# A change to a kernel

A Trainium2 kernel in raw Bass for eight cores. Each change is traced through the code before it is run; then its result is given, and at the end why.

## The inputs

From the reference program:

~~~python
kernel_name = 'mk_recurrent_d1_jaxref_1024_42da5b'
def setup_inputs(seed: int = 0):
    np.random.seed(seed)
    _w = jnp.asarray
    def _L0_attn_setup():
        import jax, jax.numpy as jnp
        import numpy as np
        DIM_IN, DIM_OUT, DIM_INNER = (1024, 1024, 512)
        key = jax.random.key(seed)
        k1, k2, k3, k4 = jax.random.split(key, 4)
        x = jax.random.normal(k1, (4, 2048, DIM_IN), dtype=jnp.float32)
        w_qkv = jax.random.uniform(k2, (DIM_INNER * 3, DIM_IN), dtype=jnp.float32, minval=-1.0, maxval=1.0) / np.sqrt(DIM_IN)
        w_out = jax.random.uniform(k3, (DIM_OUT, DIM_INNER), dtype=jnp.float32, minval=-1.0, maxval=1.0) / np.sqrt(DIM_INNER)
        b_out = jax.random.uniform(k4, (DIM_OUT,), dtype=jnp.float32, minval=-1.0, maxval=1.0) / np.sqrt(DIM_INNER)
        return {'x': x, 'w_qkv': w_qkv, 'w_out': w_out, 'b_out': b_out}
    _L0_attn_in = _L0_attn_setup()
    def _L0_ffn_setup():
        import jax, jax.numpy as jnp
        import numpy as np
        DIM = 1024
        HIDDEN = 3072
        SCALE = 1.0 / 127.0
        def _dequant(w_int, dtype):
            return w_int.astype(dtype) * jnp.asarray(SCALE, dtype)
        key = jax.random.key(seed)
        k_x, k_g, k_u, k_d = jax.random.split(key, 4)
        x = jax.random.normal(k_x, (4, 2048, DIM), dtype=jnp.float32)
        w_gate = jax.random.randint(k_g, (HIDDEN, DIM), -127, 128, dtype=jnp.int32)
        w_up = jax.random.randint(k_u, (HIDDEN, DIM), -127, 128, dtype=jnp.int32)
        w_down = jax.random.randint(k_d, (DIM, HIDDEN), -127, 128, dtype=jnp.int32)
        return {'x': x, 'w_gate': w_gate, 'w_up': w_up, 'w_down': w_down}
    _L0_ffn_in = _L0_ffn_setup()
    _d = {
        "L0_attn_x": _L0_attn_in["x"],
        "L0_attn_w_qkv": _L0_attn_in["w_qkv"],
        "L0_attn_w_out": _L0_attn_in["w_out"],
        "L0_attn_b_out": _L0_attn_in["b_out"],
        "L0_ffn_w_gate": _L0_ffn_in["w_gate"],
        "L0_ffn_w_up": _L0_ffn_in["w_up"],
        "L0_ffn_w_down": _L0_ffn_in["w_down"],
    }
    _x0 = _d["L0_attn_x"]
    _d["L0_attn_x"] = jax.random.normal(jax.random.fold_in(jax.random.key(seed), 1), (8, 2048, 1024), dtype=_x0.dtype)
    del _x0
    return _d
~~~

## The kernel

This version passes the check below.

~~~python
import math
import contextlib
import numpy as np
import concourse.bass as bass
import concourse.mybir as mybir
import concourse.bass_utils as _bu
from concourse.bass_utils import run_bass_kernel_spmd
F32 = mybir.dt.float32
FP16 = mybir.dt.float16
I32 = mybir.dt.int32
AF = mybir.ActivationFunctionType
ALU = mybir.AluOpType
AX = mybir.AxisListType
T = 2048
D = 1024
DQ = 512
HID = 3072
NT = T // 128
KD = D // 128
KQ = DQ // 128
EPS = 1e-5
C_ATT = 1.0 / math.sqrt(DQ)
C127 = 1.0 / 127.0
C127SQ = 1.0 / (127.0 * 127.0)
NEG = -1.0e30
SA = 64.0
SP = 16.0
SG = 1.0 / 16.0
SD = 64.0
SH = 1.0 / 512.0
ENGINES = ("sy", "gp", "te", "ve", "se")
A11, A12, A22, S1, S2, S3, S4 = range(7)
LEFT = {1: A11, 2: A12, 3: S4, 4: A22, 5: S1, 6: S2, 7: S3}
B11, B12, B21, B22 = range(4)
T1, T2, T3, N4 = range(4)
RIGHT = {1: ("b", B11), 2: ("b", B21), 3: ("b", B22), 4: ("t", N4),
         5: ("t", T1), 6: ("t", T2), 7: ("t", T3)}
NTB = 4
NCELL = 6
CELL_STEPS = [("g", 1), ("g", 6), ("g", 5), ("u", 1), ("u", 6), ("u", 5), ("g", 2),
              ("g", 3), ("g", 7), ("u", 2), ("u", 3), ("u", 7), ("g", 4), ("u", 4)]
DOWN_STEPS = [1, 6, 5, 7, 3, 4, 2]
NSLOT = NCELL * len(CELL_STEPS) + NCELL * len(DOWN_STEPS)
NGRP = NSLOT // 2
RING = 11
class Queues:
    def __init__(self):
        self.ops = {e: [] for e in ENGINES}
        self.cnt = {}
        self.seen = {e: {} for e in ENGINES}
    def sem(self, name):
        self.cnt[name] = 0
    def wait(self, eng, *toks):
        for tok in toks:
            if tok is None:
                continue
            sem, val = tok
            assert 0 < val <= self.cnt[sem], (eng, tok, self.cnt[sem])
            if self.seen[eng].get(sem, 0) < val:
                self.seen[eng][sem] = val
                self.ops[eng].append(("w", sem, val))
    def op(self, eng, fn, inc=True):
        sem = {"te": "pe", "ve": "ve", "se": "se", "gp": "gp"}[eng]
        self.ops[eng].append(("c", fn, sem if inc else None, 1))
        if not inc:
            return None
        self.cnt[sem] += 1
        return (sem, self.cnt[sem])
    def dma(self, eng, out, in_, sem):
        self.ops[eng].append(("c", lambda e: e.dma_start(out=out, in_=in_), sem, 16))
        self.cnt[sem] += 16
        return (sem, self.cnt[sem])
    def flip(self, eng, out, in_, sem):
        self.ops[eng].append(("c", lambda e: e.dma_start_transpose(out=out, in_=in_), sem, 16))
        self.cnt[sem] += 16
        return (sem, self.cnt[sem])
    def tok(self, sem):
        return (sem, self.cnt[sem])
def build_program():
    nc = bass.Bass("TRN2", target_bir_lowering=False)
    x_d = nc.dram_tensor("x", [T, D], F32, kind="ExternalInput")
    wqkvT_d = nc.dram_tensor("wqkvT", [D, 3 * DQ], F32, kind="ExternalInput")
    woutT_d = nc.dram_tensor("woutT", [DQ, D], F32, kind="ExternalInput")
    brow_d = nc.dram_tensor("brow", [1, D], F32, kind="ExternalInput")
    wprep_d = nc.dram_tensor("wprep", [3 * NCELL, 128, 4, 1024], I32, kind="ExternalInput")
    ident_d = nc.dram_tensor("ident", [128, 128], F32, kind="ExternalInput")
    mask_d = nc.dram_tensor("mask", [128, 128], F32, kind="ExternalInput")
    out_d = nc.dram_tensor("out", [T, D], F32, kind="ExternalOutput")
    sscr_d = nc.dram_tensor("sscr", [T, D], F32)
    xs_d = nc.dram_tensor("xs_scr", [8, 128, 2, 7, 4, 128], FP16)
    wst_d = nc.dram_tensor("wst_scr", [128, NSLOT, 1024], FP16)
    off = [16896]
    def place(name, shape, dtype, at=None):
        nbytes = int(np.prod(shape[1:])) * mybir.dt.size(dtype)
        o = off[0] if at is None else at
        o = (o + 31) // 32 * 32
        t = nc.alloc_sbuf_tensor_at(name, list(shape), dtype, offset=o)
        off[0] = max(off[0], o + nbytes)
        assert off[0] <= 229200, (name, off[0])
        return t.ap()
    ident = place("identf", [128, 128], F32)
    maskt = place("maskt", [128, 128], F32)
    bbc_off = (off[0] + 31) // 32 * 32
    b_bc = place("b_bc", [128, D], F32)
    brow = place("brow_s", [1, D], F32, at=bbc_off)
    ones1 = place("ones1", [1, 128], F32)
    st12 = place("st12", [128, 4, 12], F32)
    mv = place("mv", [128, 4, 2], F32)
    stdv = place("stdv", [128, 4], F32)
    inv = place("inv", [128, 4], F32)
    negmi = place("negmi", [128, 4], F32)
    negmax = place("negmax", [128, 1], F32)
    negcm = place("negcm", [128, 1], F32)
    rsum = [place(f"rsum{i}", [128, 1], F32) for i in range(2)]
    invr = [place(f"invr{i}", [128, 1], F32) for i in range(2)]
    epsb = place("epsb", [128, 1], F32)
    warm = place("warm", [128, 1], F32)
    warm_pe = place("warm_pe", [128, 128], FP16)
    base = (off[0] + 31) // 32 * 32
    def at(kb):
        return base + int(kb * 1024)
    xnT = (place("xnT_hi", [128, NT, KD, 128], FP16, at=at(0)),
           place("xnT_lo", [128, NT, KD, 128], FP16, at=at(32)))
    qT = (place("qT_hi", [128, KQ, T], FP16, at=at(64)), place("qT_lo", [128, KQ, T], FP16, at=at(80)))
    kT = (place("kT_hi", [128, KQ, T], FP16, at=at(96)), place("kT_lo", [128, KQ, T], FP16, at=at(112)))
    vtk = (place("v_hi", [128, NT, DQ], FP16, at=at(128)), place("v_lo", [128, NT, DQ], FP16, at=at(144)))
    a_ev = place("a_ev", [128, D], F32, at=at(96))
    a_od = [place(f"a_od{i}", [128, D], F32, at=at(72 + 4 * i)) for i in range(2)]
    sfp = [place(f"s_fp{i}", [128, 4, 512], F32, at=at(104 + 8 * i)) for i in range(2)]
    ssp = [place(f"s_sp{i}", [128, 2, 4, 512], FP16, at=at(o)) for i, o in enumerate((88, 120))]
    wvf = place("wvf", [128, KD, DQ], F32, at=at(128))
    wvh = place("wvh", [128, KD, DQ], FP16, at=at(80))
    wvl = place("wvl", [128, KD, DQ], FP16, at=at(64))
    R3 = 160
    xt = [place("xt0", [128, 2, D], F32, at=at(R3)), place("xt1", [128, 2, D], F32, at=at(R3 + 33))]
    xnsc = place("xnsc", [128, 2, D], F32, at=at(R3 + 8))
    pfull = place("pfull", [128, T], F32, at=at(R3))
    pT = [[place(f"pT_{n}{i}", [128, NT, 128], FP16, at=at(o + 4 * j)) for j, n in enumerate(("hi", "lo"))]
          for i, o in enumerate((R3 + 8, 52))]
    psp = [place(f"p_{n}", [128, T], FP16, at=at(20 + 4 * j)) for j, n in enumerate(("hi", "lo"))]
    wqf = place("wqf", [128, 2, KD, 128], F32, at=at(R3 + 16))
    wqh = place("wqh", [128, 2, KD, 128], FP16, at=at(R3 + 24))
    wql = place("wql", [128, 2, KD, 128], FP16, at=at(R3 + 28))
    wo = [[place(f"wo_{n}{hw}", [128, D], FP16, at=at(R3 + o)) for hw, o in enumerate(os)]
          for n, os in (("hi", (16, 20, 24, 26)), ("lo", (18, 22, 28, 30)))]
    oaT = [(place(f"oaT_hi{i}", [128, KQ, 128], FP16, at=at(R3 + 33 + 2 * i)),
            place(f"oaT_lo{i}", [128, KQ, 128], FP16, at=at(R3 + 34 + 2 * i))) for i in range(2)]
    stl = [place("stl0", [128, D], F32, at=at(R3 + 37)), place("stl1", [128, D], F32, at=at(60))]
    wof = [place(f"wof{i}", [128, D], F32, at=at(o)) for i, o in enumerate((R3 + 8, R3 + 12, R3 + 33, R3 + 37))]
    pb = [place(f"pb{i}", [128, 4, 1024], FP16, at=at(o)) for i, o in enumerate((R3, R3 + 8, 28, 36))]
    tbuf = [place(f"tb{i}", [128, 4, 1024], FP16, at=at(o)) for i, o in enumerate((R3 + 33, 44))]
    xs = place("xs", [128, 2, 2, 7, 4, 128], FP16, at=at(0))
    ring_at = [28 + 4 * i for i in range(9)] + [64, 68]
    ring = [place(f"ring{i}", [128, 2, 1024], FP16, at=at(ring_at[i])) for i in range(RING)]
    fh = place("fh", [128, 7, 512], F32, at=at(72))
    g_s1 = place("g_s1", [128, 512], F32, at=at(86))
    g_s15 = place("g_s15", [128, 512], F32, at=at(88))
    g_u2 = place("g_u2", [128, 512], F32, at=at(90))
    g_c11 = place("g_c11", [128, 512], F32, at=at(92))
    u_s1 = place("u_s1", [128, 512], F32, at=at(94))
    hA = (place("hA_hi", [128, 7, 12, 256], FP16, at=at(96)),
          place("hA_lo", [128, 7, 12, 256], FP16, at=at(138)))
    u_s15 = place("u_s15", [128, 512], F32, at=at(180))
    u_u2 = place("u_u2", [128, 512], F32, at=at(182))
    d_s1 = [place(f"d_s1{i}", [128, 512], F32, at=at(184 + 2 * i)) for i in range(2)]
    d_g = [place(f"d_g{i}", [128, 512], F32, at=at(188 + 2 * i)) for i in range(2)]
    sx = [place(f"sx{i}", [128, 2, 512], F32, at=at(192 + 4 * i)) for i in range(2)]
    d_u2 = [fh[:, 3], fh[:, 4]]
    d_s15 = [fh[:, 5], fh[:, 6]]
    ps = nc.alloc_psum_tensor("ps", [128, 4096], F32).ap()
    psA = ps[:, 0:2048]
    psB = ps[:, 2048:3072]
    psC = ps[:, 3072:4096]
    def bank(b):
        return ps[:, b * 512:(b + 1) * 512]
    k = Queues()
    sems = (["pe", "ve", "se", "gp", "dC", "dC2", "dX0", "dX1", "dX2", "dX3", "dWq0", "dWq1", "dWv0", "dWv1", "dWv2", "dWv3", "dWo", "dS0", "dS1",
             "dP0", "dP1", "dQ0", "dQ1", "dZ0", "dZ1", "dXS", "dXT", "dT0", "dT1", "dG0", "dG1", "dE0", "dE1", "dL0", "dL1"]
            + [f"dO{i}" for i in range(8)]
            + [f"rg{i}" for i in range(RING)])
    for s in sems:
        k.sem(s)
    def copy(eng, out, in_, scale=None):
        if eng == "se":
            if scale is None:
                return k.op("se", lambda e: e.activation(out, in_, AF.Copy))
            return k.op("se", lambda e: e.activation(out, in_, AF.Copy, scale=scale))
        return k.op("ve", lambda e: e.tensor_copy(out, in_))
    def tt(out, a, b, op):
        return k.op("ve", lambda e: e.tensor_tensor(out, a, b, op))
    def gp_tt(out, a, b, op):
        return k.op("gp", lambda e: e.tensor_tensor(out, a, b, op))
    def stt(out, a, sc, b, op0, op1):
        return k.op("ve", lambda e: e.scalar_tensor_tensor(out, a, sc, b, op0, op1))
    def mm(out, lhsT, rhs, start, stop, inc=False, shared=False):
        return k.op("te", lambda e: e.matmul(out, lhsT, rhs, start=start, stop=stop,
                                             skip_group_check=shared), inc=inc)
    def mm_group(out, terms):
        n = len(terms)
        tok = None
        for j, (lhsT, rhs) in enumerate(terms):
            tok = mm(out, lhsT, rhs, j == 0, j == n - 1, inc=(j == n - 1))
        return tok
    def three(a, b):
        return [(a[0], b[0]), (a[0], b[1]), (a[1], b[0])]
    x_r = x_d.ap().rearrange("(i p) d -> i p d", p=128)
    wq_r = wqkvT_d.ap().rearrange("(c p) e -> p c e", p=128)
    NP = NT // 2
    x_tok = {}
    ln_used = {}
    wq_tok = [None] * 8
    wsplit = [None] * 8
    wuse = [None] * 8
    def x_load(z, h):
        eng = "sy"
        if z >= 2:
            eng = "se"
            k.wait("se", ln_used[z - 2, h])
        x_tok[z, h] = k.dma(eng, xt[z % 2][:, h], x_r[z + 8 * h], f"dX{2 * (z % 2) + h}")
    def wq_load(mi):
        eng = "sy" if mi < 2 else "se"
        if mi >= 2:
            k.wait("se", wsplit[mi - 2])
        wq_tok[mi] = k.dma(eng, wqf[:, mi % 2], wq_r[:, :, mi * 128:(mi + 1) * 128], f"dWq{mi % 2}")
    x_load(0, 0)
    x_load(0, 1)
    t_const = k.dma("sy", ident, ident_d.ap(), "dC")
    t_wv = [k.dma("sy", wvf[:, 2 * q:2 * q + 2], wq_r[:, 2 * q:2 * q + 2, 1024:1536], f"dWv{q}") for q in range(4)]
    x_load(1, 0)
    x_load(1, 1)
    k.dma("sy", maskt, mask_d.ap(), "dC2")
    t_rows = k.dma("sy", brow, brow_d.ap(), "dC2")
    t_zero = k.op("ve", lambda e: e.memset(warm_pe, 0.0))
    k.wait("te", t_zero)
    for _ in range(100):
        mm(bank(0)[:, 0:128], warm_pe, warm_pe, True, True, shared=True)
    t_ones = k.op("ve", lambda e: e.memset(ones1, 1.0))
    t_eps = k.op("ve", lambda e: e.memset(epsb, EPS))
    k.wait("se", t_eps)
    k.op("se", lambda e: e.activation(warm, epsb, AF.Sqrt, bias=epsb))
    def w_split(mi):
        k.wait("ve", wq_tok[mi])
        if mi >= 2:
            k.wait("ve", wuse[mi - 2])
        t = k.op("ve", lambda e: e.tensor_scalar_mul(wqh[:, mi % 2], wqf[:, mi % 2], SA))
        k.wait("ve", t)
        wsplit[mi] = stt(wql[:, mi % 2], wqf[:, mi % 2], SA, wqh[:, mi % 2], ALU.mult, ALU.subtract)
    wv_hi = [None] * 4
    wv_ok = [None] * 4
    def wv_round(eng, q):
        c = slice(2 * q, 2 * q + 2)
        k.wait(eng, t_wv[q])
        if eng == "ve":
            wv_hi[q] = k.op("ve", lambda e: e.tensor_scalar_mul(wvh[:, c], wvf[:, c], SA))
        else:
            wv_hi[q] = copy("se", wvh[:, c], wvf[:, c], scale=SA)
    def wv_rest(q):
        c = slice(2 * q, 2 * q + 2)
        k.wait("ve", wv_hi[q], t_wv[q])
        wv_ok[q] = stt(wvl[:, c], wvf[:, c], SA, wvh[:, c], ALU.mult, ALU.subtract)
    ln_std = {}
    ln_inv = {}
    def ln_stats(z, h):
        s = 2 * (z % 2) + h
        src = xt[z % 2][:, h]
        k.wait("ve", x_tok[z, h])
        k.op("ve", lambda e: e.bn_stats(st12[:, s, 0:6], src[:, 0:512]))
        t = k.op("ve", lambda e: e.bn_stats(st12[:, s, 6:12], src[:, 512:1024]))
        k.wait("ve", t)
        t = k.op("ve", lambda e: e.bn_aggr(mv[:, s], st12[:, s]))
        k.wait("se", t)
        if z >= 2:
            k.wait("se", ln_inv[z - 2, h])
        ln_std[z, h] = k.op("se", lambda e: e.activation(stdv[:, s:s + 1], mv[:, s, 1:2], AF.Sqrt, bias=epsb))
    def ln_factors(z, h):
        s = 2 * (z % 2) + h
        k.wait("ve", ln_std[z, h])
        if z >= 2:
            k.wait("ve", ln_used[z - 2, h])
        t = k.op("ve", lambda e: e.reciprocal(inv[:, s:s + 1], stdv[:, s:s + 1]))
        k.wait("ve", t)
        ln_inv[z, h] = k.op("ve", lambda e: e.tensor_scalar(negmi[:, s:s + 1], mv[:, s, 0:1], inv[:, s:s + 1],
                                                            -1.0, ALU.mult, ALU.mult))
    pe_turn = {}
    def ln_apply(z, h):
        s = 2 * (z % 2) + h
        k.wait("se", ln_inv[z, h])
        if z:
            k.wait("se", pe_turn[z - 1, h])
        ln_used[z, h] = k.op("se", lambda e: e.activation(
            xnsc[:, h], xt[z % 2][:, h], AF.Identity, bias=negmi[:, s:s + 1], scale=inv[:, s:s + 1]))
    ps_free = {0: (), 1: ()}
    def turn_rows(z, h):
        pst = (psC, psB)[h]
        k.wait("te", ln_used[z, h], *ps_free[h], t_const)
        for c in range(KD):
            o = pst[:, c * 128:(c + 1) * 128]
            i_ = xnsc[:, h, c * 128:(c + 1) * 128]
            pe_turn[z, h] = k.op("te", lambda e, o=o, i_=i_: e.transpose(o, i_, ident), inc=(c % 4 == 3))
            if c == 3:
                pe_turn[z, h, "first"] = pe_turn[z, h]
    xn_ok = {}
    s_tok = {}
    spill = {}
    s4_ok = {}
    od_ok = {}
    def evac_act(z, h):
        for half in range(2):
            cs = slice(4 * half, 4 * half + 4)
            src = (psC, psB)[h][:, half * 512:(half + 1) * 512].rearrange("p (c n) -> p c n", c=4)
            k.wait("se", pe_turn[z, h] if half else pe_turn[z, h, "first"])
            s_tok[h, half] = copy("se", xnT[0][:, z + 8 * h, cs], src)
    def evac_ve(z, h):
        for half in range(2):
            cs = slice(4 * half, 4 * half + 4)
            src = (psC, psB)[h][:, half * 512:(half + 1) * 512].rearrange("p (c n) -> p c n", c=4)
            k.wait("ve", s_tok[h, half])
            xn_ok[z + 8 * h] = tt(xnT[1][:, z + 8 * h, cs], src, xnT[0][:, z + 8 * h, cs], ALU.subtract)
        ps_free[h] = (xn_ok[z + 8 * h],)
    def keep_odd(z):
        k.wait("se", xn_ok[z + 8], s4_ok.get(z - 2))
        od_ok[z] = copy("se", a_od[z % 2], psB)
        ps_free[1] += (od_ok[z],)
    shi = {}
    slo = {}
    def sums(z):
        k.wait("gp", xn_ok[z], s4_ok.get(z - 1))
        t = gp_tt(a_ev, xnT[0][:, z].rearrange("p c n -> p (c n)"), xnT[1][:, z].rearrange("p c n -> p (c n)"), ALU.add)
        a11, a12 = a_ev[:, 0:512], a_ev[:, 512:1024]
        a21, a22 = a_od[z % 2][:, 0:512], a_od[z % 2][:, 512:1024]
        out = sfp[z % 2]
        k.wait("gp", od_ok[z], shi.get(z - 2), slo.get(z - 2))
        t1 = gp_tt(out[:, 0], a21, a22, ALU.add)
        k.wait("gp", t)
        gp_tt(out[:, 2], a11, a21, ALU.subtract)
        k.wait("gp", t1)
        t2 = gp_tt(out[:, 1], out[:, 0], a11, ALU.subtract)
        k.wait("gp", t2)
        s4_ok[z] = gp_tt(out[:, 3], a12, out[:, 1], ALU.subtract)
    def sums_split(z):
        dst = ssp[z % 2]
        k.wait("se", s4_ok[z], spill.get(z - 2))
        shi[z] = copy("se", dst[:, 0], sfp[z % 2])
        k.wait("gp", shi[z], spill.get(z - 2))
        slo[z] = gp_tt(dst[:, 1], sfp[z % 2], dst[:, 0], ALU.subtract)
        for hl in range(2):
            k.wait("sy", xn_ok[z], xn_ok[z + 8], slo[z])
            k.dma("sy", xs_d.ap()[z, :, hl, 0:2], xnT[hl][:, z].rearrange("p (a c) n -> p a c n", a=2), f"dZ{z % 2}")
            k.dma("sy", xs_d.ap()[z, :, hl, 2], xnT[hl][:, z + 8, 4:8], f"dZ{z % 2}")
            spill[z] = k.dma("sy", xs_d.ap()[z, :, hl, 3:7],
                             dst[:, hl].rearrange("p s (c n) -> p s c n", c=4), f"dZ{z % 2}")
    bank_free = {}
    def v_part(tc, b, quarters):
        k.wait("te", xn_ok[tc], *bank_free.get(b, ()))
        for q in quarters:
            k.wait("te", wv_hi[q])
            for hl, w in ((0, wvh), (1, wvh), (0, wvl)):
                if w is wvl:
                    k.wait("te", wv_ok[q])
                for kc in (2 * q, 2 * q + 1):
                    fin = kc == KD - 1 and w is wvl
                    t = mm(bank(b), xnT[hl][:, tc, kc], w[:, kc], kc == 0 and hl == 0 and w is wvh, fin, inc=fin)
        return t
    def evac_hi(b, t, dst, before=()):
        k.wait("se", t, *before)
        return copy("se", dst[0], bank(b))
    def evac_lo(b, t_hi, dst):
        k.wait("ve", t_hi)
        t = tt(dst[1], bank(b), dst[0], ALU.subtract)
        bank_free[b] = (t,)
        return t
    ln_stats(0, 0)
    ln_factors(0, 0)
    ln_apply(0, 0)
    turn_rows(0, 0)
    ln_stats(0, 1)
    ln_factors(0, 1)
    wv_round("ve", 0)
    evac_act(0, 0)
    ln_apply(0, 1)
    evac_ve(0, 0)
    wv_rest(0)
    v_part(0, 2, (0,))
    turn_rows(0, 1)
    wv_round("ve", 1)
    evac_act(0, 1)
    wv_round("se", 2)
    wv_rest(1)
    v_part(0, 2, (1,))
    evac_ve(0, 1)
    v_part(8, 3, (0, 1))
    wv_round("se", 3)
    wv_rest(2)
    keep_odd(0)
    x_load(2, 0)
    x_load(2, 1)
    ln_stats(1, 0)
    wv_rest(3)
    ln_factors(1, 0)
    ln_apply(1, 0)
    x_load(3, 0)
    ln_stats(1, 1)
    ln_factors(1, 1)
    k.wait("gp", wv_ok[3])
    sums(0)
    def v_evac(z, h, b, t):
        dst = [vtk[hl][:, z + 8 * h] for hl in range(2)]
        evac_lo(b, evac_hi(b, t, dst), dst)
    vt = [v_part(0, 2, (2, 3)), None]
    turn_rows(1, 0)
    vt[1] = v_part(8, 3, (2, 3))
    evac_act(1, 0)
    ln_apply(1, 1)
    turn_rows(1, 1)
    x_load(3, 1)
    ln_stats(2, 0)
    evac_ve(1, 0)
    ln_factors(2, 0)
    v_evac(0, 0, 2, vt[0])
    ln_stats(2, 1)
    evac_act(1, 1)
    evac_ve(1, 1)
    ln_apply(2, 0)
    x_load(4, 0)
    ln_factors(2, 1)
    v_evac(0, 1, 3, vt[1])
    ln_apply(2, 1)
    x_load(4, 1)
    def catch_up():
        keep_odd(1)
        sums(1)
        for h in range(2):
            ln_stats(3, h)
        sums_split(0)
        for h in range(2):
            ln_factors(3, h)
        wq_load(0)
        wq_load(1)
    for z in range(2, NP + 1):
        last = z == NP
        for h in range(2):
            b = 2 * (z % 2) + h
            t = v_part(z - 1 + 8 * h, b, range(4))
            if not last:
                turn_rows(z, h)
            v_evac(z - 1, h, b, t)
            if not last:
                evac_act(z, h)
                evac_ve(z, h)
            if z == 2 and h == 0:
                catch_up()
            if z + 1 < NP:
                ln_apply(z + 1, h)
                if z + 3 < NP:
                    x_load(z + 3, h)
            if z + 2 < NP:
                ln_stats(z + 2, h)
        if not last:
            keep_odd(z)
            sums(z)
        sums_split(z - 1)
        if z + 2 < NP:
            for h in range(2):
                ln_factors(z + 2, h)
        if z == NP - 2:
            w_split(0)
        if z == NP - 1:
            w_split(1)
    NUNIT = 3 * NCELL
    NEARLY = 7
    early_at = {2: 0, 6: 1, 10: 2, 13: 3, 16: 4, 20: 5, 23: 6}
    st_tok = [None] * NUNIT
    ld_tok = [None] * NUNIT
    ve_unit = [None] * NUNIT
    pe_ln = pe_turn[NP - 1, 1]
    def prep_load(u):
        if u >= NEARLY:
            k.wait("gp", pe_qkv)
        if u >= 2:
            k.wait("gp", st_tok[u - 2])
        else:
            k.wait("gp", pe_ln)
        ld_tok[u] = k.dma("gp", pb[u % 2 + (2 if u >= NEARLY else 0)], wprep_d.ap()[u], f"dP{u % 2}")
    def prep_slot(u, pr):
        kind, c = u // NCELL, u % NCELL
        if kind == 2:
            return NCELL * len(CELL_STEPS) + NCELL * DOWN_STEPS.index(pr) + c
        return len(CELL_STEPS) * c + CELL_STEPS.index(("gu"[kind], pr))
    def prep_unit(u):
        early = u < NEARLY
        b, t_ = (pb[u % 2], tbuf[0]) if early else (pb[2 + u % 2], tbuf[1])
        k.wait("ve", ld_tok[u])
        if early:
            k.wait("ve", st_tok[u - 1] if u else ln_used[NP - 1, 1])
        if u > NEARLY:
            k.wait("ve", st_tok[u - 1])
        a1 = tt(t_[:, T1], b[:, B12], b[:, B11], ALU.subtract)
        tt(t_[:, T3], b[:, B22], b[:, B12], ALU.subtract)
        k.wait("ve", a1)
        a2 = tt(t_[:, T2], b[:, B22], t_[:, T1], ALU.subtract)
        k.wait("ve", a2)
        a4 = ve_unit[u] = tt(t_[:, N4], b[:, B21], t_[:, T2], ALU.subtract)
        eng, sem = ("sy", f"dQ{u % 2}") if early else ("gp", f"dG{u % 2}")
        k.wait(eng, ld_tok[u], a4)
        for pr in range(1, 8):
            where, j = RIGHT[pr]
            src = (b if where == "b" else t_)[:, j]
            st_tok[u] = k.dma(eng, wst_d.ap()[:, prep_slot(u, pr)], src, sem)
        if u + 2 < (NEARLY if early else NUNIT):
            prep_load(u + 2)
    se_exp = [None] * NT
    pe_sc = [None] * NT
    ve_mask = [None] * NT
    ptr_done = [None] * NT
    p_split = [None] * NT
    p_ready = [None] * NT
    av_done = [None] * NT
    inv_ok = [None] * NT
    oa_ok = [None] * NT
    kq_ok = [None] * 4
    wo_lo = [None] * KQ
    sc_free = {}
    tr_free = {}
    av_free = None
    out_free = None
    stl_sent = [None, None]
    pj_ok = [None] * NT
    FLIP = 4
    def sc_base(i):
        return 1024 if i < 8 and i % 2 else 0
    def scores(i):
        qi = slice(i * 128, (i + 1) * 128)
        ncols = (i + 1) * 128
        for b in range((ncols + 511) // 512):
            nb = min(512, ncols - b * 512)
            kj = slice(b * 512, b * 512 + nb)
            lo = sc_base(i) + b * 512
            k.wait("te", kq_ok[i // 4], *sc_free[lo // 512])
            terms = []
            for kc in range(KQ):
                terms += three([qT[0][:, kc, qi], qT[1][:, kc, qi]], [kT[0][:, kc, kj], kT[1][:, kc, kj]])
            pe_sc[i] = mm_group(ps[:, lo:lo + nb], terms)
    def sc_mask(i):
        lo = sc_base(i) + i * 128
        dg = ps[:, lo:lo + 128]
        k.wait("ve", pe_sc[i])
        ve_mask[i] = tt(dg, dg, maskt, ALU.add)
    def softmax(i):
        row = ps[:, sc_base(i):sc_base(i) + (i + 1) * 128]
        k.wait("ve", ve_mask[i])
        if i:
            k.wait("ve", se_exp[i - 1])
        t = k.op("ve", lambda e: e.reduce_max(negmax, row, axis=AX.X, negate=True))
        k.wait("ve", t)
        t = k.op("ve", lambda e: e.tensor_scalar_mul(negcm, negmax, C_ATT / (SA * SA)))
        k.wait("se", t)
        if i:
            k.wait("se", p_split[i - 1] if i > FLIP else ptr_done[i - 1])
        else:
            k.wait("se", *early_sent)
        if i >= 2:
            k.wait("se", inv_ok[i - 2])
        se_exp[i] = k.op("se", lambda e: e.activation(pfull[:, 0:(i + 1) * 128], row, AF.Exp, bias=negcm,
                                                      scale=C_ATT / (SA * SA), accum_out=rsum[i % 2]))
        for b in range((i + 4) // 4):
            sc_free[sc_base(i) // 512 + b] = (se_exp[i],)
    prep_load(0)
    prep_load(1)
    k.wait("te", t_ones, t_rows, *ps_free[1])
    for n in range(2):
        t_b = mm(psB[:, n * 512:(n + 1) * 512], ones1, brow[:, n * 512:(n + 1) * 512], True, True, inc=(n == 1))
    k.wait("se", t_b)
    se_bbc = copy("se", b_bc, psB)
    bank_free[4] = bank_free[5] = (se_bbc,)
    bank_free[6] = bank_free[7] = ps_free[0]
    all_ok = (xn_ok[NP - 1], xn_ok[NT - 1])
    room_ok = (s4_ok[NP - 1], slo[NP - 1], spill[NP - 2], spill[NP - 1])
    wo_r = woutT_d.ap().rearrange("(c p) o -> p c o", p=128)
    def wo_split(hw):
        k.wait("se", t_wo, wsplit[6], wsplit[7], wuse[6], wuse[7] if hw == 3 else None)
        t = copy("se", wo[0][hw], wof[hw], scale=SD)
        k.wait("ve", t)
        wo_lo[hw] = stt(wo[1][hw], wof[hw], SD, wo[0][hw], ALU.mult, ALU.subtract)
    grp = 0
    for mi in range(8):
        if 1 <= mi < 7:
            w_split(mi + 1)
        for n in range(4):
            b = grp % 8
            k.wait("te", wsplit[mi], *all_ok, *bank_free.get(b, ()))
            terms = []
            for kc in range(KD):
                terms += three([wqh[:, mi % 2, kc], wql[:, mi % 2, kc]],
                               [xnT[0][:, 4 * n:4 * n + 4, kc], xnT[1][:, 4 * n:4 * n + 4, kc]])
            t = mm_group(bank(b), terms)
            cols = slice(n * 512, (n + 1) * 512)
            dst = [x[:, mi % 4, cols] for x in (qT if mi < 4 else kT)]
            room = room_ok if mi >= 2 else ()
            t = evac_hi(b, t, dst, room)
            k.wait("ve", *room)
            t = evac_lo(b, t, dst)
            if mi == 7:
                kq_ok[n] = t
                if n == 0:
                    early_sent = (st_tok[NEARLY - 1], st_tok[NEARLY - 2])
                    sc_free.update({x: bank_free[x] for x in range(4)})
                    wo_split(0)
                elif n == 1:
                    scores(0)
                    sc_mask(0)
                    softmax(0)
                    wo_split(1)
                elif n == 2:
                    scores(1)
                    sc_mask(1)
                    wo_split(2)
            if grp in early_at:
                prep_unit(early_at[grp])
            grp += 1
        wuse[mi] = k.tok("pe")
        if mi + 2 < 8:
            wq_load(mi + 2)
        if mi == 6:
            k.wait("sy", st_tok[NEARLY - 1], st_tok[NEARLY - 2], ve_unit[NEARLY - 1])
            for hw in range(KQ):
                t_wo = k.dma("sy", wof[hw], wo_r[:, hw], "dWo")
    pe_qkv = k.tok("pe")
    tr_free = {4: bank_free[4]}
    av_free = bank_free[6]
    out_free = {7: bank_free[7], 5: bank_free[5]}
    k.wait("gp", k.tok("dZ0"), k.tok("dZ1"), pe_qkv)
    prep_load(NEARLY)
    prep_load(NEARLY + 1)
    ring_tok = [None] * (NTB * NGRP)
    ring_use = [None] * (NTB * NGRP)
    RING_A = 6
    def ring_load(n):
        if n >= NTB * NGRP:
            return
        gi = n % NGRP
        if n >= RING:
            k.wait("sy", ring_use[n - RING])
        elif n >= RING_A:
            k.wait("sy", k.tok("pe"), *stl_sent)
        if n < RING:
            k.wait("sy", st_tok[NUNIT - 1], st_tok[NUNIT - 2])
        ring_tok[n] = k.dma("sy", ring[n % RING], wst_d.ap()[:, 2 * gi:2 * gi + 2], f"rg{n % RING}")
    def turn(i, ready):
        k.wait("te", se_exp[i], *tr_free[4])
        for j in range(i + 1):
            o = bank(4)[:, j * 128:(j + 1) * 128]
            i_ = pfull[:, j * 128:(j + 1) * 128]
            t = k.op("te", lambda e, o=o, i_=i_: e.transpose(o, i_, ident), inc=(j == i))
        ptr_done[i] = t
        src = bank(4).rearrange("p (c n) -> p c n", c=4)[:, 0:i + 1]
        k.wait("se", t)
        if i == 0:
            k.wait("se", wo_lo[1])
        hi, lo = (x[:, 0:i + 1] for x in pT[i % 2])
        t2 = copy("se", hi, src, scale=SP)
        k.wait("ve", t2)
        done = stt(lo, src, SP, hi, ALU.mult, ALU.subtract)
        tr_free[4] = (done,)
        ready.append(done)
    def flip(i):
        n = (i + 1) * 128
        k.wait("se", se_exp[i], p_ready[i - 1])
        t = copy("se", psp[0][:, 0:n], pfull[:, 0:n], scale=SP)
        k.wait("ve", t, p_ready[i - 1])
        p_split[i] = stt(psp[1][:, 0:n], pfull[:, 0:n], SP, psp[0][:, 0:n], ALU.mult, ALU.subtract)
        for hl, tk in ((0, t), (1, p_split[i])):
            k.wait("sy", tk, av_done[i - 2])
            p_ready[i] = k.flip("sy", pT[i % 2][hl][:, 0:i + 1], psp[hl][:, 0:n], f"dT{i % 2}")
    def values(i, ready):
        nonlocal av_free
        k.wait("te", *av_free, *ready, p_ready[i])
        for j in range(i + 1):
            for m in range(KQ):
                o = bank(6)[:, m * 128:(m + 1) * 128]
                ds = slice(m * 128, (m + 1) * 128)
                for q, (va, pa) in enumerate(three([vtk[0][:, j, ds], vtk[1][:, j, ds]],
                                                   [pT[i % 2][0][:, j], pT[i % 2][1][:, j]])):
                    fin = j == i and q == 2
                    t = mm(o, va, pa, j == 0 and m == 0 and q == 0, fin, inc=fin and m == KQ - 1, shared=True)
        av_done[i] = t
        hi, lo = oaT[i % 2]
        hi, lo = (x.rearrange("p c n -> p (c n)") for x in (hi, lo))
        k.wait("se", t, wo_lo[KQ - 1])
        t = copy("se", hi, bank(6), scale=SG)
        k.wait("ve", t)
        oa_ok[i] = stt(lo, bank(6), SG, hi, ALU.mult, ALU.subtract)
        av_free = (oa_ok[i],)
    def project(i, n2):
        cols = slice(n2 * 512, (n2 + 1) * 512)
        oa = oaT[i % 2]
        ob = (7, 5)[n2]
        k.wait("te", oa_ok[i], *out_free[ob])
        terms = []
        for kc in range(KQ):
            terms += three([oa[0][:, kc], oa[1][:, kc]], [wo[0][kc][:, cols], wo[1][kc][:, cols]])
        t = mm_group(bank(ob), terms)
        k.wait("ve", t, inv_ok[i], stl_sent[i % 2], wo_lo[KQ - 1])
        t = stt(stl[i % 2][:, cols], bank(ob), invr[i % 2], b_bc[:, cols], ALU.mult, ALU.add)
        out_free[ob] = (t,)
        if n2 == 1:
            pj_ok[i] = t
            k.wait("sy", t)
            stl_sent[i % 2] = k.dma("sy", sscr_d.ap()[i * 128:(i + 1) * 128], stl[i % 2], f"dS{i % 2}")
    unit_at = {1, 3, 4, 6, 7, 9, 10, 11, 12, 13, 14}
    unit = NEARLY
    for i in range(NT):
        if 8 <= i + 1 < NT:
            scores(i + 1)
            sc_mask(i + 1)
        ready = []
        if i < FLIP:
            turn(i, ready)
        if i >= 8:
            project(i - 1, 0)
        iv, rs = invr[i % 2], rsum[i % 2]
        k.wait("ve", se_exp[i], pj_ok[i - 2] if i >= 2 else None)
        t = k.op("ve", lambda e, iv=iv, rs=rs: e.reciprocal(iv, rs))
        k.wait("ve", t)
        inv_ok[i] = k.op("ve", lambda e, iv=iv: e.tensor_scalar_mul(iv, iv, 1.0 / (SA * SP * SG * SD)))
        if i + 1 < NT:
            softmax(i + 1)
            if i + 1 >= FLIP:
                flip(i + 1)
        if i + 2 < 8:
            scores(i + 2)
            sc_mask(i + 2)
        if i == 0:
            wo_split(3)
        if 0 < i < 8:
            project(i - 1, 0)
        values(i, ready)
        if i:
            project(i - 1, 1)
        if i in unit_at:
            prep_unit(unit)
            unit += 1
        if i == 12:
            xs_tok = [k.dma("gp", xs[:, 0], xs_d.ap()[0], "dXS")]
        if i == NT - 2:
            assert unit == NUNIT
            k.wait("sy", p_ready[NT - 1], k.tok("dZ0"), k.tok("dZ1"))
            xs_tok.append(k.dma("sy", xs[:, 1], xs_d.ap()[1], "dXT"))
            for n in range(RING_A):
                ring_load(n)
    project(NT - 1, 0)
    project(NT - 1, 1)
    for n in range(RING_A, RING):
        ring_load(n)
    free = {0: sc_free[0][0], 1: sc_free[1][0], 2: sc_free[2][0], 3: sc_free[3][0], 4: tr_free[4][0],
            5: out_free[5][0], 6: av_free[0], 7: out_free[7][0]}
    se_att = k.tok("se")
    ve_att = k.tok("ve")
    pe_att = k.tok("pe")
    k.wait("se", pe_att, ve_att)
    k.wait("ve", pe_att, se_att)
    GB = {"g": (0, 1, 2), "u": (3, 4, 5)}
    DB = {1: (6, 7), 2: (6, 7), 6: (1, 4), 7: (1, 4), 4: (1, 4), 5: (2, 5), 3: (2, 5)}
    slot_no = [0]
    d_busy = {}
    h_ready = {}
    pe_down = None
    se_u2g = None
    def product(tb, kind, pr):
        b = GB[kind][{1: 0, 2: 0, 6: 1, 7: 1, 4: 1, 5: 2, 3: 2}[pr]]
        n, s = divmod(slot_no[0], 2)
        slot_no[0] += 1
        k.wait("te", ring_tok[n], *xs_tok, free[b])
        c = LEFT[pr]
        for hp in range(2):
            o = bank(b)[:, hp * 256:(hp + 1) * 256]
            for kc in range(4):
                w = ring[n % RING][:, s, hp * 512 + kc * 128: hp * 512 + (kc + 1) * 128]
                for hl in range(2):
                    fin = hp == 1 and kc == 3 and hl == 1
                    t = mm(o, w, xs[:, :, hl, c, kc], pr in (1, 6, 5) and hp == 0 and kc == 0 and hl == 0,
                           fin, inc=fin, shared=True)
        if s == 1:
            ring_use[n] = t
            ring_load(n + RING)
        return t
    def tail_ops(c, tk):
        t_s1 = [None]
        def s12():
            k.wait("ve", tk["h21"], *d_busy.get("f34", ()))
            t = tt(fh[:, S1], u_s1, fh[:, A22], ALU.add)
            k.wait("ve", t, tk["h11"])
            t_s1[0] = tt(fh[:, S2], fh[:, S1], fh[:, A11], ALU.subtract)
        def s34():
            k.wait("ve", *d_busy.get("f56", ()))
            tk["s3"] = tt(fh[:, S3], fh[:, A11], u_s1, ALU.subtract)
            k.wait("ve", t_s1[0], tk["h12"])
            tk["s4"] = tt(fh[:, S4], fh[:, A12], fh[:, S2], ALU.subtract)
        def dst(hl, lo, hi):
            return hA[hl][:, lo:hi, 2 * c:2 * c + 2].rearrange("p s a n -> p s (a n)")
        def hi_a():
            k.wait("se", pe_down, tk["h22"], tk["h11"], tk["h12"])
            tk["ha"] = copy("se", dst(0, 0, 3), fh[:, 0:3])
        def hi_s():
            k.wait("se", tk["s4"])
            tk["hs"] = copy("se", dst(0, 3, 7), fh[:, 3:7])
        def lo_a():
            k.wait("ve", tk["ha"])
            tk["la"] = h_ready[(c, "a")] = tt(dst(1, 0, 3), fh[:, 0:3], dst(0, 0, 3), ALU.subtract)
        def lo_s():
            k.wait("ve", tk["hs"])
            h_ready[(c, "s")] = tt(dst(1, 3, 7), fh[:, 3:7], dst(0, 3, 7), ALU.subtract)
        return {0: [s12], 1: [s34, hi_a], 2: [lo_a, hi_s], 3: [lo_s]}
    def silu(out, in_, scale):
        return k.op("se", lambda e: e.activation(out, in_, AF.Silu, scale=scale))
    def cell(tb, c, tail, prev):
        tk = {}
        for idx, (kind, pr) in enumerate(CELL_STEPS):
            t = product(tb, kind, pr)
            a, b, g = (bank(x) for x in GB[kind])
            if kind == "g":
                if pr == 1:
                    k.wait("se", t, prev.get("c21g"))
                    tk["s1g"] = copy("se", g_s1, a)
                    free[0] = tk["s1g"]
                elif pr == 6:
                    k.wait("ve", t, tk["s1g"], prev.get("h12"))
                    free[1] = tk["u2g"] = tt(g_u2, b, g_s1, ALU.add)
                elif pr == 5:
                    k.wait("ve", t, tk["s1g"], prev.get("h22"))
                    free[2] = tk["s15g"] = tt(g_s15, g, g_s1, ALU.add)
                elif pr == 2:
                    k.wait("se", t, prev.get("h21"))
                    free[0] = tk["sg11"] = silu(g_c11, a, C127)
                elif pr == 3:
                    k.wait("ve", t, tk["u2g"])
                    free[2] = x = tt(g_u2, g, g_u2, ALU.add)
                    k.wait("se", x)
                    tk["sg12"] = silu(g_u2, g_u2, C127)
                elif pr == 7:
                    k.wait("ve", t, tk["s15g"])
                    free[1] = x = tt(g_s15, b, g_s15, ALU.add)
                    k.wait("se", x)
                    tk["sg22"] = silu(g_s15, g_s15, C127)
                else:
                    k.wait("ve", t, tk["h11"])
                    free[1] = tk["c21g"] = tt(g_c11, b, g_s1, ALU.add)
                    k.wait("se", tk["c21g"])
                    tk["sg21"] = silu(g_c11, g_c11, C127)
            else:
                if pr == 1:
                    k.wait("se", t, prev.get("s3"))
                    free[3] = tk["s1u"] = copy("se", u_s1, a)
                elif pr == 6:
                    k.wait("ve", t, tk["s1u"])
                    free[4] = tk["u2u"] = tt(u_u2, b, u_s1, ALU.add)
                elif pr == 5:
                    k.wait("ve", t, tk["s1u"])
                    free[5] = tk["s15u"] = tt(u_s15, g, u_s1, ALU.add)
                elif pr == 2:
                    k.wait("ve", t, tk["sg11"], prev.get("ha"), prev.get("la"))
                    free[3] = tk["h11"] = stt(fh[:, A11], a, SH, g_c11, ALU.mult, ALU.mult)
                elif pr == 3:
                    k.wait("ve", t, tk["u2u"])
                    free[5] = x = tt(fh[:, A12], g, u_u2, ALU.add)
                    k.wait("ve", x, tk["sg12"])
                    tk["h12"] = stt(fh[:, A12], fh[:, A12], SH, g_u2, ALU.mult, ALU.mult)
                elif pr == 7:
                    k.wait("ve", t, tk["s15u"])
                    free[4] = x = tt(fh[:, A22], b, u_s15, ALU.add)
                    k.wait("ve", x, tk["sg22"])
                    tk["h22"] = stt(fh[:, A22], fh[:, A22], SH, g_s15, ALU.mult, ALU.mult)
                else:
                    k.wait("ve", t)
                    free[4] = x = tt(u_s1, b, u_s1, ALU.add)
                    k.wait("ve", x, tk["sg21"])
                    tk["h21"] = stt(u_s1, u_s1, SH, g_c11, ALU.mult, ALU.mult)
            for fn in tail.get(idx, ()):
                fn()
        return tk
    x_q = x_d.ap().rearrange("(i p) (b n) -> i b p n", p=128, b=2)
    s_q = sscr_d.ap().rearrange("(i p) (b n) -> i b p n", p=128, b=2)
    o_q = out_d.ap().rearrange("(i p) (b n) -> i b p n", p=128, b=2)
    blk_no = [0]
    sx_tok = {}
    sx_use = {}
    o_tok = {}
    all_blk = []
    for tb in range(NTB):
        for (ha, hb) in ((1, 1), (0, 1), (1, 0), (0, 0)):
            for j in range(2):
                all_blk.append((2 * tb + j + 8 * ha, hb))
    def sx_load(n):
        if n >= len(all_blk):
            return
        ti, hb = all_blk[n]
        if n >= 2:
            k.wait("gp", sx_use[n - 2])
        k.wait("gp", *s_all)
        k.dma("gp", sx[n % 2][:, 0], s_q[ti, hb], f"dL{n % 2}")
        sx_tok[n] = k.dma("gp", sx[n % 2][:, 1], x_q[ti, hb], f"dL{n % 2}")
    s_all = (k.tok("dS0"), k.tok("dS1"))
    sx_load(0)
    sx_load(1)
    def finish_block(buf, t_g):
        n = blk_no[0]
        blk_no[0] += 1
        ti, hb = all_blk[n]
        k.wait("ve", t_g, sx_tok[n])
        t = tt(buf, buf, sx[n % 2][:, 0], ALU.mult)
        k.wait("ve", t)
        sx_use[n] = t = tt(buf, buf, sx[n % 2][:, 1], ALU.add)
        eng = "sy" if n >= len(all_blk) - 2 else "gp"
        k.wait(eng, t)
        o_tok[n] = k.dma(eng, o_q[ti, hb], buf, f"dE{n % 2}" if eng == "sy" else f"dO{n % 8}")
        sx_load(n + 2)
        return o_tok[n]
    SC = C127SQ / SH
    def down(tb, tail):
        nonlocal pe_down
        tk = {}
        for idx, pr in enumerate(DOWN_STEPS):
            banks = DB[pr]
            fresh = pr in (1, 6, 5)
            c = LEFT[pr]
            split = tb == NTB - 1 and idx == len(DOWN_STEPS) - 1
            ts = [None, None]
            first_slot = slot_no[0]
            slot_no[0] += NCELL
            for js in ((0,), (1,)) if split else ((0, 1),):
                for u in range(NCELL):
                    n, s = divmod(first_slot + u, 2)
                    k.wait("te", ring_tok[n], *(free[banks[j]] for j in js), h_ready[(u, "a" if c < 3 else "s")])
                    for hp in range(2):
                        w = ring[n % RING][:, s, hp * 512:(hp + 1) * 512]
                        for j in js:
                            for hl in range(2):
                                first = fresh and u == 0 and hp == 0 and hl == 0
                                fin = u == NCELL - 1 and hp == 1 and hl == 1
                                last = hl == 1 and hp == 1
                                ts[j] = mm(bank(banks[j]), hA[hl][:, c, 2 * u + hp, j * 128:(j + 1) * 128], w,
                                           first, fin, inc=last, shared=True)
                    if s == 1 and js[-1] == 1:
                        ring_use[n] = ts[1]
                        ring_load(n + RING)
                    if idx == 0 and u in tail:
                        for fn in tail[u]:
                            fn()
            done = []
            for j in range(2):
                b = bank(banks[j])
                t = ts[j]
                if pr == 1:
                    k.wait("se", t, d_busy.get(("s1", j)))
                    free[banks[j]] = tk["s1", j] = copy("se", d_s1[j], b)
                elif pr == 6:
                    k.wait("ve", t, tk["s1", j], h_ready[(NCELL - 1, "s")])
                    free[banks[j]] = tk["u2", j] = tt(d_u2[j], b, d_s1[j], ALU.add)
                elif pr == 5:
                    k.wait("ve", t, tk["s1", j])
                    free[banks[j]] = tk["s15", j] = tt(d_s15[j], b, d_s1[j], ALU.add)
                elif pr == 2:
                    k.wait("se", t, d_busy.get(("g", j)))
                    free[banks[j]] = x = silu(d_g[j], b, SC)
                    done.append((d_g[j], x))
                else:
                    buf, prevt = {7: (d_s15[j], tk.get(("s15", j))), 3: (d_u2[j], tk.get(("u2", j))),
                                  4: (d_s1[j], tk.get(("s1", j)))}[pr]
                    k.wait("ve", t, prevt)
                    free[banks[j]] = x = tt(buf, b, buf, ALU.add)
                    k.wait("se", x)
                    done.append((buf, silu(buf, buf, SC)))
            for j, (buf, x) in enumerate(done):
                tk["o", pr, j] = finish_block(buf, x)
                if pr == 2:
                    d_busy["g", j] = tk["o", pr, j]
        d_busy["s1", 0] = tk["o", 4, 0]
        d_busy["s1", 1] = tk["o", 4, 1]
        d_busy["f34"] = (tk["o", 3, 0], tk["o", 3, 1])
        d_busy["f56"] = (tk["o", 7, 0], tk["o", 7, 1])
        pe_down = k.tok("pe")
    prev = {}
    for tb in range(NTB):
        tail = {}
        prev = {}
        for c in range(NCELL):
            prev = cell(tb, c, tail, prev)
            tail = tail_ops(c, prev)
        pe_cells = k.tok("pe")
        if tb + 1 < NTB:
            k.wait("gp", pe_cells)
            for pr in range(2):
                t_xs = k.dma("gp", xs[:, pr], xs_d.ap()[2 * (tb + 1) + pr], "dXS")
        down(tb, tail)
        if tb + 1 < NTB:
            xs_tok = [t_xs]
    for s in sems:
        if s.startswith("d") or s.startswith("rg"):
            k.wait("sy", k.tok(s))
    with contextlib.ExitStack() as stack:
        sem_objs = {s: stack.enter_context(nc.semaphore(s)) for s in k.cnt}
        block = stack.enter_context(nc.Block())
        def body(eng_name):
            def run(eng):
                for item in k.ops[eng_name]:
                    if item[0] == "w":
                        eng.wait_ge(sem_objs[item[1]], item[2])
                    else:
                        _, fn, inc, amt = item
                        ins = fn(eng)
                        if inc is not None:
                            ins.then_inc(sem_objs[inc], amt)
            return run
        block.sync(body("sy"))
        block.gpsimd(body("gp"))
        block.tensor(body("te"))
        block.vector(body("ve"))
        block.scalar(body("se"))
    return nc
_PROG_CACHE = {}
def _lay_gu(w):
    a = w.T.reshape(2, 4, 128, 2, NCELL, 2, 128)
    a = a.transpose(4, 2, 0, 3, 5, 1, 6)
    return a.reshape(NCELL, 128, 4, 1024)
def _lay_d(w):
    a = w.T.reshape(2, NCELL, 2, 128, 2, 512)
    a = a.transpose(1, 3, 0, 4, 2, 5)
    return a.reshape(NCELL, 128, 4, 1024)
def kernel(L0_attn_x, L0_attn_w_qkv, L0_attn_w_out, L0_attn_b_out,
           L0_ffn_w_gate, L0_ffn_w_up, L0_ffn_w_down):
    x = np.ascontiguousarray(np.asarray(L0_attn_x, dtype=np.float32))
    wqkvT = np.ascontiguousarray(np.asarray(L0_attn_w_qkv, dtype=np.float32).T)
    woutT = np.ascontiguousarray(np.asarray(L0_attn_w_out, dtype=np.float32).T)
    brow = np.ascontiguousarray(np.asarray(L0_attn_b_out, dtype=np.float32).reshape(1, D))
    wprep = np.ascontiguousarray(np.concatenate([
        _lay_gu(np.asarray(L0_ffn_w_gate, dtype=np.int32)),
        _lay_gu(np.asarray(L0_ffn_w_up, dtype=np.int32)),
        _lay_d(np.asarray(L0_ffn_w_down, dtype=np.int32))], axis=0))
    ident = np.eye(128, dtype=np.float32)
    mask = np.where(np.arange(128)[None, :] > np.arange(128)[:, None],
                    np.float32(NEG), np.float32(0.0)).astype(np.float32)
    if "p" not in _PROG_CACHE:
        _PROG_CACHE["p"] = build_program()
    nc = _PROG_CACHE["p"]
    in_maps = []
    for c in range(8):
        in_maps.append({
            "x": np.ascontiguousarray(x[c]),
            "wqkvT": wqkvT, "woutT": woutT, "brow": brow, "wprep": wprep,
            "ident": ident, "mask": mask,
        })
    res = run_bass_kernel_spmd(nc, in_maps, core_ids=list(range(8)))
    return np.stack([res.results[c]["out"] for c in range(8)], axis=0)
~~~

## The check

Each version is built for the chip and then run in the instruction-level simulator with its race detector on. The run must end, and the outputs must be finite and agree with the reference within bounds. A version can fail by a data race, a semaphore race, a deadlock, NaN or inf, wrong values, a read of memory that it has not written, or a refusal by the build. The simulator fills memory that was never written with NaN and refuses most reads of bytes that still belong to an earlier tile.

## Change 1, to the kernel above

~~~diff
--- before.py
+++ after.py
@@ -914,6 +914,17 @@
         o_tok[n] = k.dma(eng, o_q[ti, hb], buf, f"dE{n % 2}" if eng == "sy" else f"dO{n % 8}")
         sx_load(n + 2)
         return o_tok[n]
+    def finish_half(buf, b, cs, t, before):
+        n = len(all_blk) - 1
+        ti, hb = all_blk[n]
+        k.wait("se", t, before)
+        x = k.op("se", lambda e: e.activation(buf[:, cs], b[:, cs], AF.Silu, scale=SC))
+        k.wait("ve", x, sx_tok[n])
+        t = tt(buf[:, cs], buf[:, cs], sx[n % 2][:, 0, cs], ALU.mult)
+        k.wait("ve", t)
+        t = tt(buf[:, cs], buf[:, cs], sx[n % 2][:, 1, cs], ALU.add)
+        k.wait("sy", t)
+        k.dma("sy", o_q[ti, hb][:, cs], buf[:, cs], f"dE{n % 2}")
     SC = C127SQ / SH
     def down(tb, tail):
         nonlocal pe_down
@@ -926,7 +937,12 @@
             ts = [None, None]
             first_slot = slot_no[0]
             slot_no[0] += NCELL
-            for js in ((0,), (1,)) if split else ((0, 1),):
+            halves = (slice(0, 256), slice(256, 512))
+            t_half = []
+            passes = [((0, 1), slice(0, 512))]
+            if split:
+                passes = [((0,), slice(0, 512))] + [((1,), cs) for cs in halves]
+            for js, cs in passes:
                 for u in range(NCELL):
                     n, s = divmod(first_slot + u, 2)
                     k.wait("te", ring_tok[n], *(free[banks[j]] for j in js), h_ready[(u, "a" if c < 3 else "s")])
@@ -937,14 +953,15 @@
                                 first = fresh and u == 0 and hp == 0 and hl == 0
                                 fin = u == NCELL - 1 and hp == 1 and hl == 1
                                 last = hl == 1 and hp == 1
-                                ts[j] = mm(bank(banks[j]), hA[hl][:, c, 2 * u + hp, j * 128:(j + 1) * 128], w,
-                                           first, fin, inc=last, shared=True)
-                    if s == 1 and js[-1] == 1:
+                                ts[j] = mm(bank(banks[j])[:, cs], hA[hl][:, c, 2 * u + hp, j * 128:(j + 1) * 128],
+                                           w[:, cs], first, fin, inc=last, shared=True)
+                    if s == 1 and js[-1] == 1 and cs.stop == 512:
                         ring_use[n] = ts[1]
                         ring_load(n + RING)
                     if idx == 0 and u in tail:
                         for fn in tail[u]:
                             fn()
+                t_half.append(ts[js[-1]])
             done = []
             for j in range(2):
                 b = bank(banks[j])
@@ -958,6 +975,9 @@
                 elif pr == 5:
                     k.wait("ve", t, tk["s1", j])
                     free[banks[j]] = tk["s15", j] = tt(d_s15[j], b, d_s1[j], ALU.add)
+                elif split and j == 1:
+                    for cs, th in zip(halves, t_half[1:]):
+                        finish_half(d_g[j], b, cs, th, d_busy.get(("g", j)))
                 elif pr == 2:
                     k.wait("se", t, d_busy.get(("g", j)))
                     free[banks[j]] = x = silu(d_g[j], b, SC)
@@ -971,7 +991,7 @@
                     done.append((buf, silu(buf, buf, SC)))
             for j, (buf, x) in enumerate(done):
                 tk["o", pr, j] = finish_block(buf, x)
-                if pr == 2:
+                if pr == 2 and not split:
                     d_busy["g", j] = tk["o", pr, j]
         d_busy["s1", 0] = tk["o", 4, 0]
         d_busy["s1", 1] = tk["o", 4, 1]
~~~

### Trace

1. The hunks in order.
 - Hunk 1 adds `finish_half`: a Silu on `se` of one column half of a PSUM bank into `buf`, two `ve` ops with `sx[n % 2]`, and a DMA on `sy` counted by `dE{n % 2}`.
 - Hunk 2 replaces the `js` loop by `passes`. In the split case these are (j=0, columns 0:512), (j=1, 0:256) and (j=1, 256:512).
 - Hunk 3 slices the matmul output and `w` by `cs`, restricts the `ring_use` update to `cs.stop == 512`, and appends `ts[js[-1]]` to `t_half`.
 - Hunk 4 adds the branch `elif split and j == 1`, which calls `finish_half(d_g[j], b, cs, th, ...)` twice.
 - Hunk 5 writes `d_busy["g", j]` only when not split.

2. When is `split` true? `tb == NTB - 1 and idx == len(DOWN_STEPS) - 1` gives tb=3, idx=6, pr=2. `DB[2] = (6, 7)`, so j=0 is bank 6 and j=1 is bank 7. In the other 27 down steps `passes` is one entry with both j and 0:512, so the slices cover everything and the `ring_use` condition reduces to the old one.

3. Block index. `all_blk` has 4 × 4 × 2 = 32 entries. Each `down` finishes pr 7, 3, 4, 2 with two blocks each, so 8 per tb. In tb=3, pr=7 takes 24 and 25, pr=3 takes 26 and 27, pr=4 takes 28 and 29, and pr=2 takes 30 and 31. `n = len(all_blk) - 1` is 31, the j=1 block. `finish_block` for j=0 still takes `blk_no` 30. The index is right.

4. Is `sx_tok[31]` set when `finish_half` is emitted? It runs before `finish_block` of block 30. `sx_load(n + 2)` for 31 comes from `finish_block` of block 29, at pr=4, which was emitted earlier. That load waited on `sx_use[29]`, the last reader of `sx[1]`. The operand is present and ordered by `k.wait("ve", x, sx_tok[n])`, with both DMAs of `dL1` counted in that value.

5. Accumulation. pr=2 is not in (1, 6, 5), so `fresh` is False and `first` is False for all three passes. The banks hold the pr=1 product, opened with start at u=0, hp=0, hl=0 over all 512 columns of each bank. The bits of those columns stay set, and no start matmul lands in bank 7 after that, so columns 0:256 and then 256:512 both add. Each half sees u=0..5, hp=0..1, hl=0..1, which is 24 matmuls of N=256. The sums are complete.

6. Tokens. `last = hl == 1 and hp == 1` increments `pe` once per u, so 6 per pass. If the count before the split is P, then pass 0 ends at P+6, pass 1 at P+12 and pass 2 at P+18. `t_half` is [P+6, P+12, P+18], and `zip(halves, t_half[1:])` pairs 0:256 with P+12 and 256:512 with P+18. The pairing is right. The Trainium skill states that matmuls complete in program order, so P+12 means that the first half is final.

7. Ring. NSLOT is 84 + 42 = 126, NGRP is 63 and the total is 252 groups. The last six slots are groups 249 to 251. They are read in all three passes. `ring_use` is set only in pass 2, and `ring_load(n + RING)` returns at 260 and above. No slot is overwritten under a reader.

8. `d_g[1]` reuse. The `before` argument is `d_busy.get(("g", 1))`, the out DMA of block 23 from tb=2, and the Silu waits for it. The halves write disjoint columns, and each `ve` op waits for its own predecessor. Both output DMAs add 16 to `dE1`; the only wait on that semaphore is the closing one for its full total, so no partial count can satisfy it wrongly. `tk["o", 2, 1]` is never read, since the later lines read only keys 4, 3 and 7. `SC` is assigned before `down` is called.

9. Queue order and deadlock. On `ve` the two halves of block 31 now precede the ops of block 30. They need `pe` P+12 and P+18, which depend on neither. `sy` issues the half DMAs and then block 30's DMA. All of it drains, so this costs time and forms no cycle.

10. Who touches bank 7 during the last two passes? TensorE in pass 2 writes `bank(banks[j])[:, cs]` with cs = 256:512, on 128 output partitions (all four quadrants). Its waits are `ring_tok[n]`, `free[banks[j]]` and `h_ready`. `free[7]` was last set at pr=1 by the `d_s1[1]` copy, and the wait was already met in pass 1, so `Queues.wait` emits nothing new. `ring_tok` and `h_ready` are also already seen. TensorE therefore goes from pass 1 into pass 2 without a stop.

11. ScalarE's first `finish_half` activation reads `b[:, cs]` with cs = 0:256 of bank 7. Its ordering waits are `pe` ≥ P+12 and the old `before`. The preceding ScalarE op is the Silu of bank 6, released at P+6, with 24 matmuls of pass 1 to finish in. So the read starts at about P+12, while matmuls P+13 to P+18 write columns 256:512 of the same bank.

12. Do disjoint columns close this? A bank is 512 fp32 and both halves lie in bank 7. The Trainium skill, on PSUM, says that a TensorE write and a ScalarE read of one bank × quadrant collide even at disjoint columns, raise `PSUM_COLLISION`, and mostly give the reader wrong data. It asks for semaphore guards by bank × quadrant. No wait on `te` follows the first Silu, and the first Silu does not wait for P+18. The pair is unordered in both directions.

13. Is the old split different? Before the change, the read of bank 6 overlapped writes of bank 7, and bank 7 was read only after its last matmul. `evac_act` likewise reads half 0 at `"first"`, but its halves are separate banks (psC is banks 6 and 7). Those accesses are separated by bank; the new one is not.

14. The second half's Silu waits for P+18, after the last matmul, so it is clean. The `ve` ops touch only SBUF: `d_g[1]` and `sx[1]`. Operand shapes are [128, 256] throughout, legal for their engines.

15. Weighing. Indices, sums, ring slots, DMA counts and queue order all close. What remains is the ScalarE read of bank 7 columns 0:256 against TensorE writes to bank 7 columns 256:512, with no ordering wait and near-certain overlap in time. The forecast is a PSUM bank conflict reported as a data race. The only doubt is whether the detector compares bytes alone, in which case the values would be right.

Verdict before the run: it fails with a data race (chance of passing: 11 in 100).

### Result

The version failed with a data race.

~~~text
PsumBankConflict: PSUM bank conflict (core 0): Activation READ(ps) and the earlier PE WRITE(ps) both use PSUM bank 7, partitions 0-31, and nothing orders them: the earlier instruction is PE instruction #10629 and engine Activation is only synchronized with PE instructions through #10608.
Prior Instruction I-12592 :  PE Matmult out=[dt.float32@ps_set+3840:[[4096, 128], [1, 256]]] in=[dt.float16@ring9_127_set+1280:[[2048, 128], [1, 256]], dt.float16@hA_hi_135_set+5760:[[21504, 128], [1, 128]]] start_tensor_calc=False stop_tensor_calc=False tile_size=(128, 128) tile_position=(0, 0) 
Current Instruction I-15708 : ACT Activation out=[dt.float32@d_g1_142_set:[[512, 128], [1, 256]]] in=[dt.float32@ps_set+3584:[[4096, 128], [1, 256]], 0, 0.03174406348812698, 0] func=ActivationFunctionType.Silu  update:S[se]++1
~~~

## Why change 1 failed

Another version passed the same check. Against the failing version (the hunks that bear on the fault; 5 others are left out):

~~~diff
--- before.py
+++ after.py
@@ -914,17 +921,6 @@
         o_tok[n] = k.dma(eng, o_q[ti, hb], buf, f"dE{n % 2}" if eng == "sy" else f"dO{n % 8}")
         sx_load(n + 2)
         return o_tok[n]
-    def finish_half(buf, b, cs, t, before):
-        n = len(all_blk) - 1
-        ti, hb = all_blk[n]
-        k.wait("se", t, before)
-        x = k.op("se", lambda e: e.activation(buf[:, cs], b[:, cs], AF.Silu, scale=SC))
-        k.wait("ve", x, sx_tok[n])
-        t = tt(buf[:, cs], buf[:, cs], sx[n % 2][:, 0, cs], ALU.mult)
-        k.wait("ve", t)
-        t = tt(buf[:, cs], buf[:, cs], sx[n % 2][:, 1, cs], ALU.add)
-        k.wait("sy", t)
-        k.dma("sy", o_q[ti, hb][:, cs], buf[:, cs], f"dE{n % 2}")
     SC = C127SQ / SH
     def down(tb, tail):
         nonlocal pe_down
@@ -937,12 +933,7 @@
             ts = [None, None]
             first_slot = slot_no[0]
             slot_no[0] += NCELL
-            halves = (slice(0, 256), slice(256, 512))
-            t_half = []
-            passes = [((0, 1), slice(0, 512))]
-            if split:
-                passes = [((0,), slice(0, 512))] + [((1,), cs) for cs in halves]
-            for js, cs in passes:
+            for js in ((0,), (1,)) if split else ((0, 1),):
                 for u in range(NCELL):
                     n, s = divmod(first_slot + u, 2)
                     k.wait("te", ring_tok[n], *(free[banks[j]] for j in js), h_ready[(u, "a" if c < 3 else "s")])
@@ -953,15 +944,14 @@
                                 first = fresh and u == 0 and hp == 0 and hl == 0
                                 fin = u == NCELL - 1 and hp == 1 and hl == 1
                                 last = hl == 1 and hp == 1
-                                ts[j] = mm(bank(banks[j])[:, cs], hA[hl][:, c, 2 * u + hp, j * 128:(j + 1) * 128],
-                                           w[:, cs], first, fin, inc=last, shared=True)
-                    if s == 1 and js[-1] == 1 and cs.stop == 512:
+                                ts[j] = mm(bank(banks[j]), hA[hl][:, c, 2 * u + hp, j * 128:(j + 1) * 128], w,
+                                           first, fin, inc=last, shared=True)
+                    if s == 1 and js[-1] == 1:
                         ring_use[n] = ts[1]
                         ring_load(n + RING)
                     if idx == 0 and u in tail:
                         for fn in tail[u]:
                             fn()
-                t_half.append(ts[js[-1]])
             done = []
             for j in range(2):
                 b = bank(banks[j])
@@ -975,9 +965,6 @@
                 elif pr == 5:
                     k.wait("ve", t, tk["s1", j])
                     free[banks[j]] = tk["s15", j] = tt(d_s15[j], b, d_s1[j], ALU.add)
-                elif split and j == 1:
-                    for cs, th in zip(halves, t_half[1:]):
-                        finish_half(d_g[j], b, cs, th, d_busy.get(("g", j)))
                 elif pr == 2:
                     k.wait("se", t, d_busy.get(("g", j)))
                     free[banks[j]] = x = silu(d_g[j], b, SC)
~~~

In the split step (tb=3, pr=2, banks 6 and 7) the change gave bank 7 two matmul passes: `passes = [((0,), slice(0, 512))] + [((1,), cs) for cs in halves]`. `finish_half` then runs Silu on `b[:, cs]` after `k.wait("se", t, before)`, where, for the first half, `t` is only the end of the first of these two passes.

The message fits this arithmetic. The Activation reads `ps_set+3584`, columns 0:256 of bank 7, synchronized through PE #10608. PE #10629 writes `ps_set+3840`, columns 256:512 of that bank. Its operands, `ring9` at 1280 and `hA_hi` at 5760, give u=5, hp=0, hl=0: matmul 21 of 24 in the last pass, and 10608 + 21 = 10629. No `te` wait holds that pass behind the Silu.

Deciding rule, from the message and the Trainium skill's PSUM page: PSUM is ordered by bank and quadrant, so disjoint columns do not separate engines.

Removing `finish_half`, its branch, the half passes and the `[:, cs]` slices cures it: the one Silu of bank 7 waits for the bank's last matmul, as before the change.

A chip would be harmed too: the skill page measures a ScalarE read against a TensorE write there as `PSUM_COLLISION`, the reader mostly getting wrong data.

The trace in hindsight. The forecast was right, and by the real cause. Steps 10 to 12 decided it: TensorE runs on into the last pass, the first Silu waits only for P+12, and both use bank 7. Recounted, P+12 is #10608 and the blamed matmul falls before P+18.

Step 8 is false as worded: "`tk["o", 2, 1]` is never read". For tb 0 to 2, `if pr == 2 and not split` reads it into `d_busy["g", j]`; it is unread only in the split step, so nothing else changes.

The doubt in step 15, whether the detector compares bytes alone, is settled: it reports by bank and partitions. The values with this version were not run to the end. The trace named no second fault.

To carry over. When a change splits one PSUM bank's columns into passes so that ScalarE can drain the first part early, check that TensorE's later writes to that bank and quadrant are ordered against the read; disjoint columns do not order them.
